# A change to a kernel

A Trainium2 kernel in raw Bass. Each change is traced through the code before it is run; then its result is given, and at the end why.

## The inputs

From the reference program:

~~~python
kernel_name = 'mk_perceiver_d2_seqx_r8_890e76'
~~~

The reference program's inputs, by name, type and shape:

~~~text
x: float32 [32, 64, 256]
ctx_512: float32 [32, 1601, 64]
L0_xattn_Wq: float32 [2048, 256]
L0_xattn_w_kc_q: float32 [16, 128, 192]
L0_xattn_w_kc_kv: float32 [16, 128, 64]
L0_xattn_W_qr: float32 [16, 192, 64]
L0_xattn_W_kr: float32 [16, 64, 64]
L0_xattn_Wo: float32 [256, 2048]
L0_attn_w_qkv: float32 [768, 256]
L0_attn_b_qkv: float32 [768]
L0_attn_w_out: float32 [256, 256]
L0_attn_b_out: float32 [256]
L0_ffn_Wr: float32 [16, 256]
L0_ffn_br: float32 [16]
L0_ffn_W1: float32 [1024, 256]
L0_ffn_W2: float32 [256, 1024]
L1_xattn_Wq: float32 [256, 256]
L1_xattn_Wkv_expand: float32 [512, 64]
L1_xattn_Wout: float32 [256, 256]
L1_attn_Wq: float32 [256, 2048]
L1_attn_bq: float32 [2048]
L1_attn_Wk: float32 [256, 128]
L1_attn_bk: float32 [128]
L1_attn_Wv: float32 [256, 128]
L1_attn_bv: float32 [128]
L1_attn_Wo: float32 [2048, 256]
L1_attn_bo: float32 [256]
L1_ffn_Wr: float32 [256, 8]
L1_ffn_We: float32 [8, 256, 256]
L1_ffn_be: float32 [8, 256]
~~~

## The kernel

This version passes the check below. Parts that the changes do not touch are left out, as marked.

~~~python
from contextlib import ExitStack
import concourse.bass as bass
from concourse import mybir
ALU = mybir.AluOpType
ACT = mybir.ActivationFunctionType
AX = mybir.AxisListType
F32 = mybir.dt.float32
F16 = mybir.dt.float16
I32 = mybir.dt.int32
P = 128
B, S, D = 32, 64, 256
L, DC = 1601, 64
H = 16
TOK = B * S
NT = TOK // P
KT = -(-L // P)
# ... lines 17 to 37 stand in the diff
SUMS_U, SPREAD_U, OUT_U = 7, 10, 15
SLOTS = [[(u, place) for u in range(FIRST_U[j], LAST_U + 1) for place in range(2) if place == 0 or u % 2 == 1] for j in range(2)]
def chunks_in(j, u, place):
    return [n for n in range(MAXES) if SLOTS[j][n * len(SLOTS[j]) // MAXES] == (u, place)]
# ... lines 42 to 44 left out
    def then(self, instruction, passed=None):
# ... lines 46 to 51 left out
def layernorm_rows(dve, steps, x_tiles, out_tiles, stats, mv, half_var, root, work, passed=None):
# ... lines 53 to 60 left out
    dve.tensor_scalar(half_var[:, 0:n], v, EPS, -0.5, ALU.add, ALU.mult)
    steps.then(dve.tensor_scalar(work[:, 0:n], v, EPS, None, ALU.add))
    steps.then(dve.tensor_scalar(root[:, 0:n].bitcast(I32), work[:, 0:n].bitcast(I32), 1, None, ALU.logical_shift_right))
    steps.then(dve.tensor_scalar(root[:, 0:n].bitcast(I32), root[:, 0:n].bitcast(I32), -1.0, float(0x5F3759DF), ALU.mult, ALU.add))
    for _ in range(3):
        steps.then(dve.tensor_tensor(work[:, 0:n], root[:, 0:n], root[:, 0:n], ALU.mult))
        steps.then(dve.tensor_tensor(work[:, 0:n], work[:, 0:n], half_var[:, 0:n], ALU.mult))
        steps.then(dve.scalar_tensor_tensor(out=root[:, 0:n], in0=work[:, 0:n], scalar=1.5, in1=root[:, 0:n], op0=ALU.add, op1=ALU.mult))
    for t in range(n):
        last = dve.tensor_scalar(out_tiles[t], x_tiles[t], mv[:, t, 0:1], root[:, t:t + 1], ALU.subtract, ALU.mult)
    return last
def part_one(nc, a, x_res, ident):
    with ExitStack() as ctx:
        def sb(name, shape, dt=F32):
            return ctx.enter_context(nc.sbuf_tensor(name, shape, dt))
# ... lines 76 to 82 stand in the diff
        sin = sb("sin", [P, KT, DC])
        raw = [sb(f"raw{j}", [P, KT, DC]) for j in range(2)]
        turned = sb("turned", [P, KT, DC])
        kv_pair = sb("kv_pair", [P, KT, 2, DC])
        kv = [sb(f"kv{j}", [P, KT, DC]) for j in range(2)]
        k_high = [sb(f"k_high{j}", [P, KEYS], F16) for j in range(2)]
        k_low = [sb(f"k_low{j}", [P, KEYS], F16) for j in range(2)]
        q_both = [sb(f"q_both{j}", [P, H, S], F16) for j in range(2)]
        q_shift = [sb(f"q_shift{j}", [P, H, S], F16) for j in range(2)]
        q_hi = sb("q_hi", [P, H // 2, P], F16)
# ... lines 93 to 110 stand in the diff
        rope_products = sem("rope_products")
        rope_done = sem("rope_done")
        const_made = sem("const_made")
        query_ready = sem("query_ready")
# ... lines 115 to 121 left out
        chunk_max = sem("chunk_max")
# ... lines 123 to 127 left out
        exp_done = sem("exp_done")
        value_done = sem("value_done")
        held_done = sem("held_done")
        sum_added = sem("sum_added")
        sum_ready = sem("sum_ready")
        inverted = sem("inverted")
        spread_ready = sem("spread_ready")
        doubled = sem("doubled")
        kv_filled = sem("kv_filled")
        norm_done = sem("norm_done")
        out_ready = sem("out_ready")
        x_added = sem("x_added")
        block = ctx.enter_context(nc.Block())
        def walk(engine, first, step):
            first()
            step(0, True, False)
            with engine.Fori(1, NT - 1) as i:
                step(i, False, False)
            step(NT - 1, False, True)
        @block.sync
        def _(sp):
# ... lines 149 to 151 left out
            sp.dma_start(pick[:, :, :], a["pick"]).then_inc(consts_in, 16)
            sp.dma_start(unpick[:, :, :], a["unpick"]).then_inc(consts_in, 16)
            for j in range(2):
                sp.dma_start(k_low[j][DC:P, :], a["k_rows"]).then_inc(consts_in, 16)
                sp.dma_start(q_shift[j][DC:P, :, :], a["q_rows"]).then_inc(consts_in, 16)
            def load(b, j):
                src = a["ctx"][bass.ds(b, 1), :, :].rearrange("a l d -> (a l) d")
                sp.dma_start(raw[j][0:FULL_P, :, :], src[0:FULL_P * KT, :].rearrange("(p t) d -> p t d", t=KT)).then_inc(keys_in[j], 16)
                sp.dma_start(raw[j][FULL_P:P, :, :], src[L - (P - FULL_P) * KT:L, :].rearrange("(p t) d -> p t d", t=KT)).then_inc(keys_in[j], 16)
# ... lines 161 to 163 left out
            def step(i, is_first, is_last):
# ... lines 165 to 167 left out
                        load(2 * i + j + 2, j)
            walk(sp, first, step)
        @block.gpsimd
        def _(pool):
# ... lines 172 to 193 stand in the diff
            def query_copy(tile):
                for piece in range(2):
                    act.wait_ge(query_ready, 2 * tile + piece + 1)
                    if not (isinstance(tile, int) and tile == 0):
                        act.wait_ge(stacked, 2 * tile)
                    act.activation(q_hi[:, 4 * piece:4 * piece + 4, :].rearrange("p a t -> p (a t)"), w_bank[piece][:, :], ACT.Copy).then_inc(query_high, 1)
            def key_copy(b, j, n):
                w = min(4 * P, KEYS - 512 * n)
                act.wait_ge(turned_ready, 4 * b + n + 1)
                act.activation(k_high[j][:, 512 * n:512 * n + w], w_bank[n % 2][:, 0:w], ACT.Copy).then_inc(key_high, 1)
            def double(b, j):
                act.wait_ge(rope_done, b + 1)
# ... lines 206 to 212 stand in the diff
                    act.wait_ge(shift_ready, 2 * b + c + 1)
                    act.activation(q_shift[j][DC:DC + 2, 8 * c:8 * c + 8, :].rearrange("p h s -> p (h s)"), w_bank[c][0:2, :], ACT.Copy).then_inc(shift_placed, 1)
            def first():
                act.wait_ge(consts_in, 16 * 9)
# ... lines 217 to 222 left out
            def step(i, is_first, is_last):
                for j in range(2):
                    b = 2 * i + j
                    ahead = not (is_last and j == 1)
# ... lines 227 to 243 stand in the diff
                            if u == 1:
                                fill_kv(b + 1, 1 - j, first_use=is_first and j == 0)
                            if u == 24:
# ... lines 247 to 257 stand in the diff
            def rope(b, j):
                dve.wait_ge(keys_in[j], 32 * ((b - j) // 2 + 1) if isinstance(b, int) else 16 * (b - j) + 32)
                if not (isinstance(b, int) and b == 0):
                    dve.wait_ge(turned_ready, 4 * b)
                    dve.wait_ge(kv_filled, b)
                dve.tensor_tensor(kv_pair[:, :, 0, :], raw[j][:, :, :], cos[:, :, :], ALU.mult).then_inc(rope_products, 1)
                dve.tensor_tensor(turned[:, :, 0:32], raw[j][:, :, 32:64], sin[:, :, 0:32], ALU.mult).then_inc(rope_products, 1)
                dve.tensor_tensor(turned[:, :, 32:64], raw[j][:, :, 0:32], sin[:, :, 32:64], ALU.mult).then_inc(rope_products, 1)
                dve.wait_ge(rope_products, 3 * b + 3)
                dve.tensor_tensor(kv_pair[:, :, 0, :], kv_pair[:, :, 0, :], turned[:, :, :], ALU.add).then_inc(rope_done, 1)
            def query_lows(tile):
                for piece in range(2):
# ... lines 270 to 272 left out
                    dve.tensor_tensor(lo, w_bank[piece][:, :], hi, ALU.subtract).then_inc(query_low, 1)
            def stack(b, j):
                if not (isinstance(b, int) and b < 2):
                    dve.wait_ge(score_ready, UNITS * (b - 1))
                dve.wait_ge(query_low, 2 * (b // 2) + 2 if isinstance(b, int) else b - j + 2)
                for e in range(2):
                    src = slice(DC * e, DC * e + DC)
                    dve.tensor_copy(q_both[j][0:DC, e::2, :], q_hi[src, :, S * j:S * j + S])
                    dve.tensor_copy(q_shift[j][0:DC, e::2, :], q_hi[src, :, S * j:S * j + S])
                    last = dve.tensor_copy(q_both[j][DC:P, e::2, :], q_lo[src, :, S * j:S * j + S])
                last.then_inc(stacked, 1)
            def key_lows(b, j):
                for n in range(4):
                    w = min(4 * P, KEYS - 512 * n)
                    dve.wait_ge(key_high, 4 * b + n + 1)
# ... lines 288 to 294 stand in the diff
                dve.wait_ge(max_steps, 2 * b + 1)
                dve.tensor_copy(neg_max2[:, :, 0], neg_max[:, :]).then_inc(max_steps, 1)
                dve.wait_ge(max_steps, 2 * b + 2)
                dve.tensor_tensor(neg_max2[:, :, 1], neg_max[:, :], neg_max2[:, :, 0], ALU.subtract).then_inc(shift_known, 1)
# ... lines 299 to 311 stand in the diff
                dve.tensor_tensor(xt, w_bank[0][:, 0:D], xt, ALU.add).then_inc(x_added, 1)
            def first():
                dve.memset(inv[:, :], 0.0).then_inc(const_made, 1)
                dve.wait_ge(consts_in, 16 * 9)
# ... lines 316 to 319 left out
                for n in range(MAXES):
# ... lines 321 to 323 left out
            def step(i, is_first, is_last):
                for j in range(2):
                    b = 2 * i + j
                    ahead = not (is_last and j == 1)
                    behind = not (is_first and j == 0)
# ... lines 329 to 332 left out
                        key_lows(b + 1, 1 - j)
                    for u in range(UNITS):
                        if ahead:
                            for n in chunks_in(j, u, 0) + chunks_in(j, u, 1):
# ... lines 337 to 344 stand in the diff
                        shift(b + 1)
                    if not is_last:
# ... lines 347 to 354 stand in the diff
            def queries(tile, after):
                for piece in range(2):
                    after(piece)
                    for pair in range(4):
                        for c in range(2):
                            h = 8 * piece + 2 * pair
                            last = pe.matmul(w_bank[piece][:, P * pair:P * pair + P],
                                             to_query[:, c, h:h + 2, :].rearrange("p h d -> p (h d)"),
                                             y_cols[:, c, bass.ds(tile * P, P)], start=(c == 0), stop=(c == 1))
                    last.then_inc(query_ready, 1)
            def turn_keys(b, j, n):
                for t in range(4 * n, min(4 * n + 4, KT)):
                    last = pe.transpose(w_bank[n % 2][:, P * (t % 4):P * (t % 4) + P],
# ... lines 368 to 379 stand in the diff
                for c in range(2):
                    for g in range(4 * c, 4 * c + 4):
# ... lines 382 to 416 stand in the diff
                queries(0, lambda piece: None)
                pe.wait_ge(doubled, 1)
                for n in range(4):
# ... lines 420 to 426 left out
                for n in range(MAXES):
# ... lines 428 to 431 left out
            def step(i, is_first, is_last):
                for j in range(2):
# ... lines 434 to 436 left out
                    behind = not (is_first and j == 0)
                    pe.wait_ge(shift_placed, 2 * b + 2)
                    for u in range(UNITS):
                        if not (is_first and j == 0 and u < 2):
                            pe.wait_ge(exp_done, UNITS * b + u - 1)
# ... lines 442 to 454 left out
                        if ahead:
                            for n in chunks_in(j, u, 0):
                                if n == 0:
                                    pe.wait_ge(stacked, nb + 1)
# ... lines 459 to 480 stand in the diff
                                    pe.wait_ge(key_high, 4 * nb + (CH * (n + 1) - 1) // 512 + 1)
                                chunk(nb, 1 - j, n)
                        if u == OUT_U and j == 0 and not is_first:
                            project(i - 1)
                        if ahead and u == 24:
# ... lines 486 to 500 stand in the diff
    with ExitStack() as ctx:
        def sb(name, shape, dt=F32):
            return ctx.enter_context(nc.sbuf_tensor(name, shape, dt))
        def sem(name):
            return ctx.enter_context(nc.semaphore(name))
        wq = sb("wq", [P, H, D])
# ... lines 507 to 513 stand in the diff
        y = sb("y", [P, 2, GT, D])
        stats = sb("stats", [P, GT, 6])
        mv = sb("mv", [P, GT, 2])
        half_var = sb("half_var", [P, GT])
        root = sb("root", [P, GT])
        work = sb("work", [P, GT])
        bank = [ctx.enter_context(nc.psum_tensor(f"fold_bank{k}", [P, 512], F32)) for k in range(8)]
        x_in = sem("x_in")
        weights_in = sem("weights_in")
# ... lines 523 to 525 left out
        rows_ready = sem("rows_ready")
        cols_ready = sem("cols_ready")
        cols_copied = sem("cols_copied")
        block = ctx.enter_context(nc.Block())
# ... lines 530 to 547 stand in the diff
                    pe.wait_ge(job_copied, n - FB + 1)
                return bank[n % FB]
            for c in range(2):
                for g in range(2):
                    out = begin()
                    for h in range(HG):
                        last = pe.matmul(out[0:96, DC * h:DC * h + DC], wqr[:, HG * g + h, 96 * c:96 * c + 96], wkr[:, HG * g + h, :], start=True, stop=True)
                    last.then_inc(job_ready, 1)
                    n += 1
            for g in range(2):
                out = begin()
                pe.wait_ge(job_copied, 4)
                for h in range(HG):
                    for c in range(2):
                        last = pe.matmul(out[:, DC * h:DC * h + DC], wkc[:, c, HG * g + h, :], qr_kr[:, c, HG * g + h, :], start=(c == 0), stop=(c == 1))
                last.then_inc(job_ready, 1)
                n += 1
            for c in range(2):
                for g in range(2):
                    out = begin()
                    pe.wait_ge(job_copied, 6)
                    for h in range(HG):
# ... lines 570 to 579 stand in the diff
            for g in range(NG):
                pe.wait_ge(rows_ready, g + 1)
                for c in range(2):
                    if g >= 2:
# ... lines 584 to 589 left out
        def _(act):
            for n, dst in enumerate(dests):
                act.wait_ge(job_ready, n + 1)
                src = bank[n % FB][0:dst.shape[0], :]
                act.activation(dst, src.rearrange("p (h d) -> p h d", d=dst.shape[-1]), ACT.Copy).then_inc(job_copied, 1)
            for g in range(NG):
                for c in range(2):
                    act.wait_ge(cols_ready, 2 * g + c + 1)
                    act.activation(y_cols[:, c, GTOK * g:GTOK * g + GTOK], bank[FB + (2 * g + c) % 4][:, :], ACT.Copy).then_inc(cols_copied, 1)
# ... lines 599 to 614 left out
HD = D // H
# ... lines 616 to 621 left out
def rank_below(dve, steps, logits, n, tri, diff, order, rank, keep, top):
    shape = [P, GT, n, n]
    flat = [t.rearrange("p t i j -> p (t i j)") for t in (diff, order)]
    steps.then(dve.tensor_tensor(diff, logits.unsqueeze(2).broadcast_to(shape), logits.unsqueeze(3).broadcast_to(shape), ALU.subtract))
    steps.then(dve.scalar_tensor_tensor(out=order.rearrange("p t i j -> p t (i j)"), in0=diff.rearrange("p t i j -> p t (i j)"), scalar=0.0,
                                        in1=tri.unsqueeze(1).broadcast_to([P, GT, n * n]), op0=ALU.is_equal, op1=ALU.mult))
    steps.then(dve.scalar_tensor_tensor(out=flat[1], in0=flat[0], scalar=0.0, in1=flat[1], op0=ALU.is_gt, op1=ALU.add))
    steps.then(dve.tensor_reduce(rank, order, AX.X, ALU.add))
    steps.then(dve.tensor_scalar(keep, rank, top - 0.5, None, ALU.is_lt))
def part_two(nc, a, out_dram, x_res, ident):
    with ExitStack() as ctx:
        def sb(name, shape, dt=F32):
            return ctx.enter_context(nc.sbuf_tensor(name, shape, dt))
        def sem(name):
            return ctx.enter_context(nc.semaphore(name))
# ... lines 637 to 643 left out
        x_wk = sb("x_wk", [DC, D])
        x_wv = sb("x_wv", [DC, D])
# ... lines 646 to 650 left out
        causal = sb("causal", [P, S])
# ... lines 652 to 658 left out
        bank = [ctx.enter_context(nc.psum_tensor(f"bank{k}", [P, 512], F32)) for k in range(8)]
# ... lines 660 to 688 left out
        ctx_first = sb("ctx_first", [DC, 2 * GT, 2, S])
        xq = sb("xq", [P, 2, GTOK])
        xk1 = sb("xk1", [P, GTOK])
        wide_k = [sb(f"wide_k{c}", [P, 2 * GT, HPC, S]) for c in range(2)]
        pair_v = sb("pair_v", [P, 2 * GT, HPC, PV])
        xs = [sb(f"xs{k}", [P, HPC, S]) for k in range(2)]
        xmax = sb("xmax", [P, 2, HPC])
        xp = [sb(f"xp{k}", [P, HPC * S]) for k in range(2)]
        xpt = [sb(f"xpt{k}", [P, 4, P]) for k in range(2)]
        xinv = sb("xinv", [P, GT, H])
# ... lines 699 to 732 left out
        spread_ready = sem("spread_ready")
# ... lines 734 to 769 left out
        block = ctx.enter_context(nc.Block())
# ... lines 771 to 792 left out
        def _(pool):
            with pool.Fori(0, NG) as g:
                def add_row(s, n):
# ... lines 796 to 798 left out
                    pool.tensor_tensor(rows, rows, att_row[s][:, :].unsqueeze(1).broadcast_to([P, GT, D]), ALU.add).then_inc(bias_added, 1)
                add_row(0, LN2 * g)
                pool.wait_ge(xk1_copied, g + 1)
                pool.tensor_tensor(wide_k[1][:, :, :, :], xk1[:, :].rearrange("p (b s) -> p b s", s=S).unsqueeze(2).broadcast_to([P, 2 * GT, HPC, S]),
                                   head_mask[:, :].unsqueeze(1).unsqueeze(3).broadcast_to([P, 2 * GT, HPC, S]), ALU.mult).then_inc(wide1_done, 1)
                for n in range(SM):
                    pool.wait_ge(xs_max, SM * g + n + 1)
                    pool.tensor_tensor(xs[n % 2][:, :, :], xs[n % 2][:, :, :], xmax[:, n % 2, :].unsqueeze(2).broadcast_to([P, HPC, S]), ALU.subtract).then_inc(xs_shifted, 1)
                add_row(1, LN2 * g + 3)
        @block.scalar
        def _(act):
            with act.Fori(0, NG) as g:
                def cols(n):
                    act.wait_ge(cols_ready, 2 * n + 1)
                    act.activation(yt[:, 0, :], bank[0][:, :], ACT.Copy).then_inc(cols_by_act, 1)
                def attention(s, n):
                    cols(LN2 * g + 3 * s)
                    lins = 4 - 2 * s
                    before = 6 * g + 4 * s
                    for c in range(lins):
                        act.wait_ge(lin_ready, before + c + 1)
                        act.activation(lin[:, c, :], bank[2 + c][:, :], ACT.Identity, bias=att_b[s][:, c:c + 1]).then_inc(lin_copied, 1)
                    act.wait_ge(att_steps, ATT_STEPS * n + 3)
                    for t in range(GT):
                        last = act.activation(att_p[:, t, :], masked[:, t, :], ACT.Exp, bias=att_shift[:, t:t + 1], scale=SCALE[s], accum_out=att_sum[:, t:t + 1])
                    last.then_inc(att_exp, 1)
                    act.wait_ge(att_turned, n + 1)
                    act.activation(att_pt[:, :], bank[1][:, :], ACT.Copy).then_inc(att_turned_copied, 1)
                attention(0, 2 * g)
                cols(LN2 * g + 1)
                for c in range(HC):
                    act.wait_ge(hidden_ready, HC * g + c + 1)
                    act.activation(hidden[:, c, :], bank[3 + c % 2][:, :], ACT.Gelu).then_inc(gelu_done, 1)
                    if c == 3:
                        act.wait_ge(keep_turned, g + 1)
                        act.activation(keep_t[:, :], bank[7][0:NB0, :], ACT.Copy).then_inc(keep_copied, 1)
                cols(LN2 * g + 2)
                for c in range(2):
                    act.wait_ge(xq_ready, 2 * g + c + 1)
                    act.activation(xq[:, c, :], bank[2 + c][:, :], ACT.Copy).then_inc(xq_copied, 1)
                act.wait_ge(xk_ready, 2 * g + 2)
                act.activation(xk1[:, :], bank[5][:, :], ACT.Copy).then_inc(xk1_copied, 1)
                for n in range(SM + 1):
                    if n < SM:
                        act.wait_ge(xs_shifted, SM * g + n + 1)
                        act.activation(xp[n % 2][:, :], xs[n % 2][:, :, :].rearrange("p h s -> p (h s)"), ACT.Exp, scale=float(HD) ** -0.5).then_inc(xp_done, 1)
                    if n >= 1:
                        act.wait_ge(xpt_ready, SM * g + n)
                        act.activation(xpt[(n - 1) % 2][:, :, :].rearrange("p a q -> p (a q)"), bank[4 + (n - 1) % 2][:, :], ACT.Copy).then_inc(xpt_copied, 1)
                act.wait_ge(xot_ready, 2 * g + 1)
                act.activation(xot[:, 0, :], bank[0][:, :], ACT.Copy).then_inc(xot_by_act, 1)
# ... lines 850 to 852 left out
                act.activation(gate[:, :, :], gate[:, :, :], ACT.Exp).then_inc(gate_exp, 1)
                act.wait_ge(gate_turned, g + 1)
                act.activation(gate_t[:, :], bank[7][0:NE, :], ACT.Copy).then_inc(gate_copied, 1)
        @block.vector
        def _(dve):
            with dve.Fori(0, NG) as g:
# ... lines 859 to 897 left out
                for c in range(HC):
                    dve.wait_ge(spread_ready, HC * g + c + 1)
                    dve.wait_ge(gelu_done, HC * g + c + 1)
                    dve.tensor_tensor(hidden[:, c, :], bank[5 + c % 2][:, :], hidden[:, c, :], ALU.mult).then_inc(hidden_masked, 1)
# ... lines 902 to 907 left out
                dve.tensor_tensor(wide_k[0][:, :, :, :], bank[4][:, :].rearrange("p (b s) -> p b s", s=S).unsqueeze(2).broadcast_to([P, 2 * GT, HPC, S]),
                                  head_mask[:, :].unsqueeze(1).unsqueeze(3).broadcast_to([P, 2 * GT, HPC, S]), ALU.mult).then_inc(wide0_done, 1)
# ... lines 910 to 915 left out
                def finish(t):
# ... lines 917 to 920 left out
                    for e in range(2):
                        last = dve.tensor_tensor(xo[:, t, :].rearrange("p (a e d) -> p a e d", e=2, d=HD)[:, :, e, :], pv[:, :, HD * e:HD * e + HD],
                                                 xinv[:, t, e::2].unsqueeze(2).broadcast_to([P, HPC, HD]), ALU.mult)
                    last.then_inc(xo_done, 1)
                for n in range(SM):
# ... lines 926 to 928 left out
                    dve.tensor_tensor(xs[n % 2][:, :, :], bank[2 + n % 2][:, :].rearrange("p (h s) -> p h s", s=S),
                                      causal[:, :].unsqueeze(1).broadcast_to([P, HPC, S]), ALU.add).then_inc(xs_masked, 1)
                    dve.wait_ge(xs_masked, SM * g + n + 1)
                    dve.tensor_reduce(xmax[:, n % 2, :], xs[n % 2][:, :, :], AX.X, ALU.max).then_inc(xs_max, 1)
# ... lines 933 to 938 left out
                for k in range(2):
                    dve.wait_ge(xout_ready, 2 * g + k + 1)
                    last = dve.tensor_tensor(x_tiles(g, 2 * k, 2), bank[2 + k][:, :], x_tiles(g, 2 * k, 2), ALU.add)
# ... lines 942 to 948 left out
                steps.then(dve.tensor_reduce(top[:, :], lg, AX.X, ALU.max))
                dve.tensor_tensor(gate[:, :, :], lg, top[:, :].unsqueeze(2).broadcast_to([P, GT, NE]), ALU.subtract).then_inc(gate_shifted, 1)
# ... lines 951 to 955 left out
                steps.then(dve.tensor_tensor(gate[:, :, :], gate[:, :, :], keep[:, :, 0:NE], ALU.mult))
                steps.then(dve.tensor_reduce(gsum[:, :], gate[:, :, :], AX.X, ALU.add))
                steps.then(dve.reciprocal(ginv[:, :], gsum[:, :]))
                steps.then(dve.tensor_tensor(gate[:, :, :], gate[:, :, :], ginv[:, :].unsqueeze(2).broadcast_to([P, GT, NE]), ALU.mult))
                for t in range(GT):
                    for e in range(NE):
# ... lines 962 to 966 left out
                        dve.scalar_tensor_tensor(out=x_tile(g, t), in0=bank[3 + e // 2][:, D * (e % 2):D * (e % 2) + D], scalar=gate[:, t, e:e + 1],
                                                 in1=x_tile(g, t), op0=ALU.mult, op1=ALU.add).then_inc(expert_added, 1)
                dve.wait_ge(expert_added, GT * NE * (g + 1))
                dve.wait_ge(gate_bias_ready, g + 1)
                for k in range(2):
                    last = dve.tensor_tensor(x_tiles(g, 2 * k, 2), bank[k][:, :], x_tiles(g, 2 * k, 2), ALU.add)
                last.then_inc(x_new, 1)
        @block.tensor
        def _(pe):
            with pe.Fori(0, NG) as g:
# ... lines 977 to 1039 left out
                for c in range(HC):
                    if c >= 2:
                        pe.wait_ge(hidden_masked, HC * g + c - 1)
                    pe.matmul(bank[5 + c % 2][:, :], spread[:, c, :], keep_t[:, :], start=True, stop=True).then_inc(spread_ready, 1)
# ... lines 1044 to 1065 left out
                for n in range(SM + 2):
                    if n < SM:
                        t, c = divmod(n, 2)
                        if n >= 2:
                            pe.wait_ge(xs_masked, SM * g + n - 1)
                        for b2 in range(2):
                            last = pe.matmul(bank[2 + n % 2][S * b2:S * b2 + S, :], xq[:, c, P * t + S * b2:P * t + S * b2 + S],
# ... lines 1073 to 1082 left out
                    if n >= 2:
                        m = n - 2
                        t, c = divmod(m, 2)
# ... lines 1086 to 1088 left out
                        for a2 in range(4):
                            pair = 4 * c + a2
                            for b2 in range(2):
                                last = pe.matmul(bank[6 + t % 2][S * b2:S * b2 + S, PV * pair:PV * pair + PV], xpt[m % 2][:, a2, S * b2:S * b2 + S],
# ... lines 1093 to 1129 left out
def fold_values(nc, a, bank, att_vo, att_row, loads):
    with ExitStack() as ctx:
        def sb(name, shape, dt=F32):
            return ctx.enter_context(nc.sbuf_tensor(name, shape, dt))
        def sem(name):
            return ctx.enter_context(nc.semaphore(name))
# ... lines 1136 to 1140 left out
        wo1 = sb("wo1", [P, H, D])
# ... lines 1142 to 1145 left out
        weights_in = sem("weights2_in")
# ... lines 1147 to 1150 left out
        block = ctx.enter_context(nc.Block())
# ... lines 1152 to 1154 left out
        def _(sp):
            for dst, name in own:
                sp.dma_start(dst, a[name]).then_inc(own_in, 16)
            for dst, name in loads:
                sp.dma_start(dst, a[name]).then_inc(weights_in, 16)
            sp.wait_ge(weights_in, 16 * len(loads))
# ... lines 1161 to 1176 left out
        def _(act):
            for s in range(2):
                act.wait_ge(joined, 2 * s + 1)
                act.activation(att_vo[s][:, :, :].rearrange("p k d -> p (k d)"), bank[2 * s][:, :], ACT.Copy).then_inc(joined_copied, 1)
        @block.vector
        def _(dve):
            dve.wait_ge(own_in, 16 * len(own))
            dve.tensor_reduce(wo1_sum[:, :], wo1[:, :, :].rearrange("p h d -> p d h"), AX.X, ALU.add).then_inc(heads_summed, 1)
            for s, bo in enumerate((bo0, bo1)):
                dve.wait_ge(joined, 2 * s + 2)
                dve.tensor_tensor(att_row[s][:, :], bank[2 * s + 1][:, 0:D], bo[:, :], ALU.add).then_inc(rows_made, 1)
def bass_perceiver_two_layers(nc, a, out):
    with ExitStack() as ctx:
        x_res = ctx.enter_context(nc.sbuf_tensor("x_res", [P, NT, D], F32))
        ident = ctx.enter_context(nc.sbuf_tensor("ident", [P, P], F32))
        part_one(nc, a, x_res, ident)
        part_two(nc, a, out, x_res, ident)
def _layouts(i):
    import numpy as np
    c = np.ascontiguousarray
    f = np.float32
    pos = np.concatenate([np.arange(FULL_P * KT).reshape(FULL_P, KT),
                          np.arange(L - (P - FULL_P) * KT, L).reshape(P - FULL_P, KT)])
    inv = (f(1.0) / (f(10000.0) ** (np.arange(0, DC, 2, dtype=f) / f(DC)))).astype(f)
    freqs = (pos[:, :, None].astype(f) * inv).astype(f)
    sin = np.repeat(np.sin(freqs), 2, axis=-1).astype(f)
    cos = np.repeat(np.cos(freqs), 2, axis=-1).astype(f)
    sin[:, :, :DC // 2] *= -1
    repeated = np.zeros((P, KT), bool)
    repeated[FULL_P:] = pos[FULL_P:] < FULL_P * KT
    k_rows = np.zeros((P - DC, KT, P), np.float16)
    k_rows[0:2] = 1
    k_rows[2] = np.where(repeated.T, -30000.0, 0.0)
    q_rows = np.zeros((P - DC, H, S), np.float16)
    q_rows[2] = 1
    out = {
# ... lines 1213 to 1219 stand in the diff
        "wqr": i["L0_xattn_W_qr"].transpose(2, 0, 1), "wkr": i["L0_xattn_W_kr"].transpose(2, 0, 1),
        "wkv": i["L0_xattn_w_kc_kv"].transpose(1, 0, 2),
        "wo": i["L0_xattn_Wo"].reshape(D, H, P).transpose(2, 1, 0),
    }
    tok = np.arange(P)
    tri = lambda n: np.broadcast_to((np.arange(n)[None, :] < np.arange(n)[:, None]).astype(f).reshape(1, n * n), (P, n * n))
    rows = lambda v: np.broadcast_to(v[None, :], (P, v.shape[0]))
    chunks = lambda w: w.reshape(2, P, -1).transpose(1, 0, 2)
    spread = np.zeros((NB0, HC, P), np.float16)
    spread[(np.arange(HF) // (HF // NB0)), np.arange(HF) // P, np.arange(HF) % P] = 1
    pair_v = np.zeros((P, 2 * GT, HPC, PV), f)
    pair_v[:S, :, :, 2 * HD] = 1
    pair_v[S:, :, :, 2 * HD + 1] = 1
    w_qkv, b_qkv = i["L0_attn_w_qkv"], i["L0_attn_b_qkv"]
    first = i["ctx_512"][:, :S, :].transpose(2, 0, 1)
    out |= {
        "att0_w": w_qkv[:2 * D].reshape(4, P, 2, P).transpose(3, 2, 0, 1), "att0_b": b_qkv[:2 * D].reshape(4, P).T,
        "att1_w": np.stack([i["L1_attn_Wv"], i["L1_attn_Wk"]]).reshape(2, 2, P, P).transpose(2, 1, 0, 3),
        "att1_b": np.stack([i["L1_attn_bv"], i["L1_attn_bk"]], axis=1),
        "wv0": w_qkv[2 * D:].reshape(2, P, D).transpose(1, 0, 2), "wo0": chunks(i["L0_attn_w_out"].T),
        "bv0": np.broadcast_to(b_qkv[2 * D:].reshape(2, P).T[:, :, None], (P, 2, P)), "bo0": rows(i["L0_attn_b_out"]),
        "wv1": i["L1_attn_Wv"].T, "wo1": i["L1_attn_Wo"].reshape(H, P, D).transpose(1, 0, 2),
        "bv1": np.broadcast_to(i["L1_attn_bv"][:, None], (P, P)), "bo1": rows(i["L1_attn_bo"]),
        "router0": chunks(i["L0_ffn_Wr"].T), "router0_b": rows(i["L0_ffn_br"]),
        "w1": chunks(i["L0_ffn_W1"].T), "w2": i["L0_ffn_W2"].T.reshape(HC, P, D).transpose(1, 0, 2),
        "x_wq": chunks(i["L1_xattn_Wq"].T), "x_wk": i["L1_xattn_Wkv_expand"][:D].T, "x_wv": i["L1_xattn_Wkv_expand"][D:].T,
        "x_wo": chunks(i["L1_xattn_Wout"].T),
        "router1": chunks(i["L1_ffn_Wr"]), "experts": i["L1_ffn_We"].reshape(NE, 2, P, D).transpose(2, 1, 0, 3), "expert_b": i["L1_ffn_be"],
        "block_mask": np.where((tok[:, None] // S) == (tok[None, :] // S), 0.0, -1e30).astype(f),
        "causal": np.where(np.arange(S)[None, :] <= (tok % S)[:, None], 0.0, -1e30).astype(f),
        "head_mask": ((tok[:, None] // HD) == np.arange(HPC)[None, :]).astype(f),
        "pair_mask": ((np.arange(D)[None, :] // HD % 2) == (tok[:, None] // S)).astype(f),
        "tri0": tri(NB0), "tri1": tri(NE), "spread": spread, "pair_v": pair_v,
        "ctx_first": np.stack([first, first], axis=2),
    }
    return {k: c(v) for k, v in out.items()}
def kernel(**inputs):
# ... lines 1257 to 1262 left out
    for name, v in _layouts({k: _np.asarray(v) for k, v in inputs.items()}).items():
        arrays[f"in_{name}"] = v
        args[name] = nc.dram_tensor(f"in_{name}", v.shape, _mybir.dt.from_np(v.dtype), kind="ExternalInput").ap()
# ... lines 1266 to 1268 left out
    return r.results[0]["out"].reshape(B, S, D)
~~~

## The check

Each version is built for the chip and then run in the instruction-level simulator with its race detector on. The run must end, and the outputs must be finite and agree with the reference within bounds. A version can fail by a data race, a semaphore race, a deadlock, NaN or inf, wrong values, a read of memory that it has not written, or a refusal by the build. The simulator fills memory that was never written with NaN and refuses most reads of bytes that still belong to an earlier tile.

## Change 1, to the kernel above

~~~diff
--- before.py
+++ after.py
@@ -17,21 +17,18 @@
 KEYS = KT * P
 FULL_P = L // KT
 QC = H * S
-PAIRS = 2 * (-(-KT // 2))
+HH = H // 2
 UNITS = 2 * KT
 CH = 416
 NCH = KEYS // CH
 QT = QC // P
 MAXES = QT * NCH
-RING = PAIRS // 2
+MR = 3
+RING = 7
 GT = 4
 NG = NT // GT
 GTOK = GT * P
 EPS = 1e-5
-def pair_of(u):
-    return divmod(u, 2) if u < UNITS - 2 else (PAIRS - 2 + u - (UNITS - 2), 0)
-def units_through(k):
-    return min(2 * k + 2, UNITS - 2) + max(0, k - (PAIRS - 3))
 FIRST_U = (5, 6)
 LAST_U = 22
 TURN_U = (1, 2)
@@ -76,7 +73,7 @@
         def sem(name):
             return ctx.enter_context(nc.semaphore(name))
         to_query = sb("to_query", [P, 2, H, DC])
-        to_out = sb("to_out", [P, H, D])
+        to_out = sb("to_out", [P, HH, D])
         y_cols = sb("y_cols", [P, 2, TOK])
         fold(nc, a, x_res, ident, to_query, to_out, y_cols)
         cos = sb("cos", [P, KT, DC])
@@ -93,18 +90,18 @@
         q_lo = sb("q_lo", [P, H // 2, P], F16)
         ident16 = sb("ident16", [P, P], F16)
         pick = sb("pick", [P, QT, QT])
-        unpick = sb("unpick", [P, QT, P])
+        unpick = sb("unpick", [P, QT // 2, P])
         maxes = sb("maxes", [P, QT, NCH])
         neg_max = sb("neg_max", [P, QT])
         neg_max2 = sb("neg_max2", [P, QT, 2], F16)
         probs = [sb(f"probs{r}", [P, 2, 512]) for r in range(RING)]
-        sums = [sb(f"sums{j}", [P, 2, 2, 512]) for j in range(2)]
-        held = sb("held", [P, 2, 512])
+        sums = [sb(f"sums{j}", [P, 2, 512]) for j in range(2)]
+        held = sb("held", [P, 512])
         inv = sb("inv", [P, P])
-        mixed = sb("mixed", [P, H, 2, S])
+        mixed = sb("mixed", [P, HH, 2, S])
         s_bank = [ctx.enter_context(nc.psum_tensor(f"s_bank{k}", [P, 512], F32)) for k in range(2)]
-        m_bank = [ctx.enter_context(nc.psum_tensor(f"m_bank{k}", [P, 512], F32)) for k in range(2)]
-        v_bank = [ctx.enter_context(nc.psum_tensor(f"v_bank{k}", [P, 512], F32)) for k in range(2)]
+        m_bank = [ctx.enter_context(nc.psum_tensor(f"m_bank{k}", [P, 512], F32)) for k in range(MR)]
+        v_bank = ctx.enter_context(nc.psum_tensor("v_bank", [P, 512], F32))
         w_bank = [ctx.enter_context(nc.psum_tensor(f"w_bank{k}", [P, 512], F32)) for k in range(2)]
         consts_in = sem("consts_in")
         keys_in = [sem(f"keys_in{j}") for j in range(2)]
@@ -172,22 +169,16 @@
             def step(i, is_first, is_last):
                 for j in range(2):
                     b = 2 * i + j
-                    done = PAIRS * b
-                    for k in range(2, PAIRS):
-                        tp, half = divmod(k, 2)
-                        pool.wait_ge(exp_done, UNITS * b + units_through(k))
-                        if tp == 1:
+                    for k in range(1, KT):
+                        pool.wait_ge(exp_done, UNITS * b + 2 * k + 2)
+                        if k == 1:
                             if not is_first:
                                 pool.wait_ge(sum_ready, b - 1)
-                            op = pool.tensor_tensor(sums[j][:, half, :, :], probs[half][:, :, :], probs[k % RING][:, :, :], ALU.add)
+                            before = probs[0]
                         else:
-                            pool.wait_ge(sum_added, done + k - 3)
-                            w = 2 if 2 * tp + 1 < KT else 1
-                            op = pool.tensor_tensor(sums[j][:, half, 0:w, :], sums[j][:, half, 0:w, :], probs[k % RING][:, 0:w, :], ALU.add)
-                        op.then_inc(sum_added, 1)
-                        if k >= PAIRS - 2:
-                            pool.wait_ge(sum_added, done + (PAIRS - 3 if half == 0 else PAIRS - 1))
-                            pool.tensor_tensor(sums[j][:, half, 0, :], sums[j][:, half, 0, :], sums[j][:, half, 1, :], ALU.add).then_inc(sum_added, 1)
+                            pool.wait_ge(sum_added, (KT - 1) * b + k - 1)
+                            before = sums[j]
+                        pool.tensor_tensor(sums[j][:, :, :], before[:, :, :], probs[k % RING][:, :, :], ALU.add).then_inc(sum_added, 1)
             walk(pool, lambda: None, step)
         @block.scalar
         def _(act):
@@ -206,7 +197,7 @@
                 act.activation(kv_pair[:, :, 1, :], kv_pair[:, :, 0, :], ACT.Copy).then_inc(doubled, 1)
             def fill_kv(b, j, first_use=False):
                 if not first_use:
-                    act.wait_ge(value_done, PAIRS * (b - 1))
+                    act.wait_ge(value_done, KT * (b - 1))
                 act.activation(kv[j][:, :, :], kv_pair[:, :, 0, :], ACT.Copy).then_inc(kv_filled, 1)
             def shift_copy(b, j):
                 for c in range(2):
@@ -227,17 +218,16 @@
                     if ahead:
                         double(b + 1, 1 - j)
                     for u in range(UNITS):
-                        k, t2 = pair_of(u)
+                        k, half = divmod(u, 2)
                         act.wait_ge(score_ready, UNITS * b + u + 1)
-                        if t2 == 0 and not (is_first and j == 0 and k < RING):
-                            act.wait_ge(value_done, PAIRS * b + k - RING + 1)
+                        if half == 0 and not (is_first and j == 0 and k < RING):
+                            act.wait_ge(value_done, KT * b + k - RING + 1)
                             kk = k - RING
                             bb = b
                             if kk < 0:
-                                kk, bb = kk + PAIRS, b - 1
-                            done = kk + 1 if kk < 2 else (kk if kk == PAIRS - 1 else kk - 1)
-                            act.wait_ge(sum_added, PAIRS * bb + done)
-                        act.activation(probs[k % RING][:, t2, :], s_bank[u % 2][:, :], ACT.Exp).then_inc(exp_done, 1)
+                                kk, bb = kk + KT, b - 1
+                            act.wait_ge(sum_added, (KT - 1) * bb + max(kk, 1))
+                        act.activation(probs[k % RING][:, half, :], s_bank[u % 2][:, :], ACT.Exp).then_inc(exp_done, 1)
                         if ahead:
                             if j == 1 and u == 1:
                                 query_copy(i + 1)
@@ -247,11 +237,10 @@
                                 shift_copy(b + 1, 1 - j)
                             if 0 <= u - TURN_U[j] < 4:
                                 key_copy(b + 1, 1 - j, u - TURN_U[j])
-                    for half in range(2):
-                        act.wait_ge(value_done, PAIRS * (b + 1))
-                        if not (is_first and j == 0):
-                            act.wait_ge(norm_done, 2 * b)
-                        act.activation(held[:, half, :], v_bank[half][:, :], ACT.Copy).then_inc(held_done, 1)
+                    act.wait_ge(value_done, KT * (b + 1))
+                    if not (is_first and j == 0):
+                        act.wait_ge(norm_done, b)
+                    act.activation(held[:, :], v_bank[:, :], ACT.Copy).then_inc(held_done, 1)
             walk(act, first, step)
         @block.vector
         def _(dve):
@@ -288,7 +277,7 @@
                     dve.tensor_tensor(k_low[j][0:DC, 512 * n:512 * n + w], w_bank[n % 2][0:DC, 0:w], k_high[j][0:DC, 512 * n:512 * n + w], ALU.subtract).then_inc(key_low, 1)
             def chunk(b, n):
                 dve.wait_ge(chunk_ready, MAXES * b + n + 1)
-                dve.tensor_reduce(maxes[:, n // NCH, n % NCH:n % NCH + 1], m_bank[n % 2][:, 0:CH], AX.X, ALU.max).then_inc(chunk_max, 1)
+                dve.tensor_reduce(maxes[:, n // NCH, n % NCH:n % NCH + 1], m_bank[n % MR][:, 0:CH], AX.X, ALU.max).then_inc(chunk_max, 1)
             def shift(b):
                 dve.wait_ge(chunk_max, MAXES * (b + 1))
                 dve.tensor_reduce(neg_max[:, :], maxes[:, :, :], AX.X, ALU.max, negate=True).then_inc(max_steps, 1)
@@ -299,13 +288,13 @@
             def invert(b):
                 dve.wait_ge(sum_ready, b + 1)
                 dve.reciprocal(inv[0:QT, :], w_bank[0][0:QT, 0:P]).then_inc(inverted, 1)
-            def normalise(b, j, half, tile):
-                dve.wait_ge(spread_ready, 2 * b + half + 1)
-                dve.wait_ge(held_done, 2 * b + half + 1)
-                if j == 0 and not (isinstance(b, int) and b == 0) and half == 0:
+            def normalise(b, j, tile):
+                dve.wait_ge(spread_ready, b + 1)
+                dve.wait_ge(held_done, b + 1)
+                if j == 0 and not (isinstance(b, int) and b == 0):
                     dve.wait_ge(out_ready, tile)
-                dve.tensor_tensor(mixed[:, 8 * half:8 * half + 8, j, :], held[:, half, :].rearrange("p (h s) -> p h s", h=8),
-                                  w_bank[half][:, :].rearrange("p (h s) -> p h s", h=8), ALU.mult).then_inc(norm_done, 1)
+                dve.tensor_tensor(mixed[:, :, j, :], held[:, :].rearrange("p (h s) -> p h s", h=HH),
+                                  w_bank[1][:, :].rearrange("p (h s) -> p h s", h=HH), ALU.mult).then_inc(norm_done, 1)
             def add_out(tile):
                 dve.wait_ge(out_ready, tile + 1)
                 xt = x_res[:, bass.ds(tile, 1), :].rearrange("p a d -> p (a d)")
@@ -337,8 +326,8 @@
                                 chunk(b + 1, n)
                         if behind and u == SUMS_U:
                             invert(b - 1)
-                        if behind and u in (SPREAD_U, SPREAD_U + 1):
-                            normalise(b - 1, 1 - j, u - SPREAD_U, i)
+                        if behind and u == SPREAD_U:
+                            normalise(b - 1, 1 - j, i)
                         if u == OUT_U and j == 0 and not is_first:
                             add_out(i - 1)
                     if ahead:
@@ -347,8 +336,7 @@
                         rope(b + 2, j)
             walk(dve, first, step)
             invert(B - 1)
-            for half in range(2):
-                normalise(B - 1, 1, half, NT - 1)
+            normalise(B - 1, 1, NT - 1)
             add_out(NT - 1)
         @block.tensor
         def _(pe):
@@ -368,12 +356,12 @@
                                         kv_pair[:, t, :, :].rearrange("p a d -> p (a d)"), ident[:, :])
                 last.then_inc(turned_ready, 1)
             def chunk(b, j, n, first_batch=False):
-                if n >= 2:
-                    pe.wait_ge(chunk_max, MAXES * b + n - 1)
+                if n >= MR:
+                    pe.wait_ge(chunk_max, MAXES * b + n - MR + 1)
                 elif not first_batch:
-                    pe.wait_ge(chunk_max, MAXES * b + n - 1)
+                    pe.wait_ge(chunk_max, MAXES * b)
                 g, c = divmod(n, NCH)
-                pe.matmul(m_bank[n % 2][:, 0:CH], q_both[j][:, 2 * g:2 * g + 2, :].rearrange("p h s -> p (h s)"),
+                pe.matmul(m_bank[n % MR][:, 0:CH], q_both[j][:, 2 * g:2 * g + 2, :].rearrange("p h s -> p (h s)"),
                           k_high[j][:, CH * c:CH * c + CH], start=True, stop=True).then_inc(chunk_ready, 1)
             def shift_rows(b, j):
                 pe.wait_ge(shift_known, b + 1)
@@ -382,35 +370,30 @@
                         last = pe.matmul(w_bank[c][0:2, P * (g % 4):P * (g % 4) + P], neg_max2[:, g, :], ident16[:, :], start=True, stop=True)
                     last.then_inc(shift_ready, 1)
             def score(b, j, u):
-                k, t2 = pair_of(u)
-                tp, half = divmod(k, 2)
-                t = 2 * tp + t2
+                t, half = divmod(u, 2)
                 keys = slice(P * t, P * t + P)
                 cols = slice(8 * half, 8 * half + 8)
                 pe.matmul(s_bank[u % 2][:, :], k_high[j][:, keys], q_both[j][:, cols, :].rearrange("p h s -> p (h s)"), start=True, stop=False)
                 pe.matmul(s_bank[u % 2][:, :], k_low[j][:, keys], q_shift[j][:, cols, :].rearrange("p h s -> p (h s)"), start=False, stop=True).then_inc(score_ready, 1)
-            def values(b, j, k):
-                tp, half = divmod(k, 2)
-                for t2 in range(2):
-                    t = 2 * tp + t2
-                    if t < KT:
-                        last = pe.matmul(v_bank[half][DC * t2:DC * t2 + DC, :], kv[j][:, t, :], probs[k % RING][:, t2, :],
-                                         start=(tp == 0), stop=(t + 2 >= KT))
+            def values(b, j, t):
+                for half in range(2):
+                    last = pe.matmul(v_bank[DC * half:DC * half + DC, :], kv[j][:, t, :], probs[t % RING][:, half, :],
+                                     start=(t == 0), stop=(t == KT - 1))
                 last.then_inc(value_done, 1)
             def add_keys(b, j):
-                pe.wait_ge(sum_added, PAIRS * (b + 1))
+                pe.wait_ge(sum_added, (KT - 1) * (b + 1))
                 for g in range(QT):
-                    last = pe.matmul(w_bank[0][0:QT, 0:P], pick[:, g, :], sums[j][:, g // 4, 0, P * (g % 4):P * (g % 4) + P], start=(g == 0), stop=(g == QT - 1))
+                    last = pe.matmul(w_bank[0][0:QT, 0:P], pick[:, g, :], sums[j][:, g // 4, P * (g % 4):P * (g % 4) + P], start=(g == 0), stop=(g == QT - 1))
                 last.then_inc(sum_ready, 1)
-            def spread_inverse(b, half):
+            def spread_inverse(b):
                 pe.wait_ge(inverted, b + 1)
-                for g in range(4):
-                    last = pe.matmul(w_bank[half][:, P * g:P * g + P], unpick[:, 4 * half + g, :], inv[:, :], start=True, stop=True)
+                for g in range(QT // 2):
+                    last = pe.matmul(w_bank[1][:, P * g:P * g + P], unpick[:, g, :], inv[:, :], start=True, stop=True)
                 last.then_inc(spread_ready, 1)
             def project(tile):
-                pe.wait_ge(norm_done, 4 * tile + 4)
-                for h in range(H):
-                    last = pe.matmul(w_bank[0][:, 0:D], mixed[:, h, :, :].rearrange("p j s -> p (j s)"), to_out[:, h, :], start=(h == 0), stop=(h == H - 1))
+                pe.wait_ge(norm_done, 2 * tile + 2)
+                for h in range(HH):
+                    last = pe.matmul(w_bank[0][:, 0:D], mixed[:, h, :, :].rearrange("p j s -> p (j s)"), to_out[:, h, :], start=(h == 0), stop=(h == HH - 1))
                 last.then_inc(out_ready, 1)
             def first():
                 pe.wait_ge(consts_in, 16 * 9)
@@ -459,22 +442,22 @@
                                 if n < NCH:
                                     pe.wait_ge(key_high, 4 * nb + (CH * (n + 1) - 1) // 512 + 1)
                                 chunk(nb, 1 - j, n)
-                        k = pair_of(u)[0]
-                        if (u < UNITS - 2 and u % 2 == 1 and k >= 1) or u >= UNITS - 2:
-                            pe.wait_ge(exp_done, UNITS * b + units_through(k - 1))
-                            if k - 1 < 2 and behind:
-                                pe.wait_ge(held_done, 2 * b)
-                            if k - 1 == 0:
+                        t = u // 2
+                        if u % 2 == 1 and t >= 1:
+                            pe.wait_ge(exp_done, UNITS * b + 2 * t)
+                            if t == 1:
+                                if behind:
+                                    pe.wait_ge(held_done, b)
                                 pe.wait_ge(kv_filled, b + 1)
-                            values(b, j, k - 1)
+                            values(b, j, t - 1)
                         if behind and u == SUMS_U:
                             if ahead:
                                 pe.wait_ge(key_low, 4 * nb + 3)
                             add_keys(b - 1, 1 - j)
-                        if behind and u in (SPREAD_U, SPREAD_U + 1):
+                        if behind and u == SPREAD_U:
                             if ahead:
                                 pe.wait_ge(key_low, 4 * nb + 4)
-                            spread_inverse(b - 1, u - SPREAD_U)
+                            spread_inverse(b - 1)
                         if ahead:
                             for n in chunks_in(j, u, 1):
                                 if n < NCH:
@@ -486,15 +469,14 @@
                             if j == 0 and not is_first:
                                 pe.wait_ge(x_added, i)
                             elif behind:
-                                pe.wait_ge(norm_done, 2 * b)
+                                pe.wait_ge(norm_done, b)
                             shift_rows(nb, 1 - j)
                     pe.wait_ge(exp_done, UNITS * (b + 1))
-                    values(b, j, PAIRS - 1)
+                    values(b, j, KT - 1)
             walk(pe, first, step)
-            pe.wait_ge(norm_done, 2 * (B - 1))
+            pe.wait_ge(norm_done, B - 1)
             add_keys(B - 1, 1)
-            for half in range(2):
-                spread_inverse(B - 1, half)
+            spread_inverse(B - 1)
             project(NT - 1)
 def fold(nc, a, x_res, ident, to_query, to_out, y_cols):
     HG = 8
@@ -507,7 +489,7 @@
         wkc = sb("wkc", [96, 2, H, P])
         wqr = sb("wqr", [DC, H, 192])
         wkr = sb("wkr", [DC, H, DC])
-        wkv = sb("wkv", [P, H, 2, DC])
+        wkv = sb("wkv", [P, H, DC])
         wo = sb("wo", [P, H, D])
         qr_kr = sb("qr_kr", [96, 2, H, DC])
         kc_kr = sb("kc_kr", [P, H, DC])
@@ -530,18 +512,18 @@
         dests = [qr_kr[:, c, HG * g:HG * g + HG, :] for c in range(2) for g in range(2)]
         dests += [kc_kr[:, HG * g:HG * g + HG, :] for g in range(2)]
         dests += [to_query[:, c, HG * g:HG * g + HG, :] for c in range(2) for g in range(2)]
-        dests += [to_out[:, 2 * g:2 * g + 2, :] for g in range(HG)]
+        dests += [to_out[:, 2 * g:2 * g + 2, :] for g in range(HH // 2)]
         FB = 4
         @block.sync
         def _(sp):
             sp.dma_start(ident[:, :], a["ident"]).then_inc(x_in, 16)
             sp.dma_start(x_res[:, :, :], a["x"].rearrange("(t p) d -> p t d", p=P)).then_inc(x_in, 16)
             for dst, name in ((wqr[:, :, :], "wqr"), (wkr[:, :, :], "wkr"), (wkc[:, :, :, :], "wkc"), (wq[:, :, :], "wq"),
-                              (wkv[:, :, 0, :], "wkv"), (wkv[:, :, 1, :], "wkv"), (wo[:, :, :], "wo")):
+                              (wkv[:, :, :], "wkv"), (wo[:, :, :], "wo")):
                 sp.dma_start(dst, a[name]).then_inc(weights_in, 16)
         @block.tensor
         def _(pe):
-            pe.wait_ge(weights_in, 16 * 7)
+            pe.wait_ge(weights_in, 16 * 6)
             n = 0
             def begin():
                 if n >= FB:
@@ -570,10 +552,12 @@
                         last = pe.matmul(out[:, DC * h:DC * h + DC], wq[:, HG * g + h, P * c:P * c + P], kc_kr[:, HG * g + h, :], start=True, stop=True)
                     last.then_inc(job_ready, 1)
                     n += 1
-            for g in range(HG):
+            for g in range(HH // 2):
                 out = begin()
-                for h in range(2):
-                    last = pe.matmul(out[:, D * h:D * h + D], wkv[:, 2 * g + h, :, :].rearrange("p a d -> p (a d)"), wo[:, 2 * g + h, :], start=True, stop=True)
+                for h in range(2 * g, 2 * g + 2):
+                    for half in range(2):
+                        last = pe.matmul(out[DC * half:DC * half + DC, D * (h - 2 * g):D * (h - 2 * g) + D],
+                                         wkv[:, HH * half + h, :], wo[:, HH * half + h, :], start=True, stop=True)
                 last.then_inc(job_ready, 1)
                 n += 1
             pe.wait_ge(x_in, 32)
@@ -1213,7 +1197,7 @@
         "x": i["x"].reshape(TOK, D), "ctx": i["ctx_512"],
         "cos": cos, "sin": sin, "k_rows": k_rows.reshape(P - DC, KEYS), "q_rows": q_rows,
         "pick": np.broadcast_to(np.eye(QT, dtype=f)[None], (P, QT, QT)),
-        "unpick": np.concatenate([np.broadcast_to(np.eye(QT, dtype=f)[:, :, None], (QT, QT, P)), np.zeros((P - QT, QT, P), f)]),
+        "unpick": np.concatenate([np.repeat(np.eye(QT, dtype=f).reshape(QT, 2, QT // 2).transpose(0, 2, 1), DC, axis=2), np.zeros((P - QT, QT // 2, P), f)]),
         "ident": np.eye(P, dtype=f), "ident16": np.eye(P, dtype=np.float16),
         "wq": i["L0_xattn_Wq"].reshape(H, P, D).transpose(1, 0, 2),
         "wkc": i["L0_xattn_w_kc_q"].reshape(H, P, 2, 96).transpose(3, 2, 0, 1),
~~~

### Trace

1. The hunks in order (KT = 13, UNITS = 26, MAXES = 32, old PAIRS = 14).
- Constants: `HH` = 8, `MR` = 3, `RING` = 7; `pair_of` and `units_through` removed.
- `to_out` [P,8,D]; `unpick` [P,4,P]; `sums` [P,2,512]; `held` [P,512]; `mixed` [P,8,2,S]; three `m_bank`, one `v_bank`.
- Pool: 12 adds per batch into `sums[j]`; `exp_done`, `sum_ready`, `sum_added`.
- ACT: `fill_kv` count; exp ring over `probs`; one `held` copy.
- DVE: `m_bank[n % MR]`; one `normalise` reading `w_bank[1]`.
- PE: `chunk`, `score`, `values`, `add_keys`, `spread_inverse`, `project`, loop waits, tail.
- `fold`: `wkv` [P,H,DC], six weight DMAs, four `to_out` jobs.
- Host: `unpick` layout.

2. Space. PSUM: 2 s + 3 m + 1 v + 2 w = 8 banks of 8. Every changed SBUF tensor shrinks; `probs` stays at 7.

3. New counts per batch: `exp_done` 26, `value_done` 13, `sum_added` 12, and 1 each for `held_done`, `spread_ready`, `norm_done`. PE calls `values(t-1)` at u = 3, 5, …, 25 (tiles 0 to 11), then `values(KT-1)`: 13 increments.

4. The `probs` ring. Slot is k % 7; with 13 tiles, batch b uses slots 0-6, then 0-5. Within a batch, k = 7 reuses slot 0: the waits are `value_done` ≥ 13b+1 (tile 0) and `sum_added` ≥ 12b + max(0,1) = 12b+1, the add k = 1 that reads `probs[0]` and `probs[1]`. k = 12: `value_done` ≥ 13b+6 (tile 5), `sum_added` ≥ 12b+5 (add k = 5 is the fifth). Correct.

Does the ring survive the batch boundary, given 13 is not a multiple of 7? At k = 0 of batch b, slot 0 last held tile 7 of b-1. The printed wait is `value_done` ≥ 13b-6 = 13(b-1)+7, which covers tiles 0 to 6 only; tile 7 needs 13(b-1)+8. Likewise kk = -7+13 = 6 gives `sum_added` ≥ 12(b-1)+6, while the add of tile 7 is number 7. In general for k = 0..5 the previous occupant is tile k+7 and the waits cover tile k+6: one short on both semaphores. k = 6 follows tile 6 of b-1, with waits 13b and 12(b-1)+12, more than enough.

5. Does another line cover the PE reader? ACT ends batch b-1 with `act.wait_ge(value_done, KT * (b + 1))`, which is 13b for that batch, before any exp of batch b. All `values` reads of b-1 are complete. That half closes.

6. Does anything cover the Pool reader? Pool's add k of batch b-1 reads `probs[k % RING]`. ACT's exp at (b, k) waits for adds up to k+6 of b-1; add k+7 reads the slot being overwritten. For b = 1, k = 0: ACT waits `sum_added` ≥ 6 and writes `probs[0][:, 0, :]`, while add 7 reads `probs[0]` and raises the count to 7.
Indirect routes from Pool to ACT: Pool increments only `sum_added`. Its printed waiters are Pool itself, ACT's ring wait, and PE's `add_keys`. `add_keys(b-1)` with wait 12b stands at `u == SUMS_U` = 7 of batch b. ACT's exp u waits `score_ready` ≥ 26b+u+1; PE's score for u ≥ 8 follows that wait in its stream, so k ≥ 4 is covered. Exps u = 0 to 7 (k = 0..3) are preceded on PE only by `add_keys(b-2)`, whose wait of 12(b-1) says nothing about batch b-1. For b = 1 there is no earlier `add_keys` at all. DVE never waits on `sum_added` in printed lines. PE lines 442 to 454 are left out; they are untouched by a diff that rescaled every `sum_added` count.
In time, add 7 depends on `exp_done` ≥ 16 and the exp at (1,0) comes ten exps later. A Pool add over 1024 fp32 costs about 2.2 µs by the figures in the Trainium skill, GPSIMD Engine Reference (4497 ns at N=2048), against roughly 1.2 µs for two exps, so Pool may truly lag. Either way no semaphore orders ACT's write after Pool's read: a write-after-read race on `probs[0..3]`, first at b = 1, u = 0.

7. Pool's own chain. k = 1 waits `exp_done` ≥ 26b+4 (tiles 0 and 1) and `sum_ready` ≥ b-1 (`add_keys(b-2)` read `sums[j]`). k = 12 waits 26b+26 and `sum_added` ≥ 12b+11, its predecessor. No cycle: ACT at (b,7) needs 12b+1, and Pool's k = 1 needs `add_keys(b-2)`, issued in batch b-1.

8. `m_bank` ring. n = 3 waits `chunk_max` ≥ 32b+1 (chunk 0, same bank); n = 31 waits 32b+29 (chunk 28, bank 1). 32 is not a multiple of 3, but n < 3 waits the full `MAXES * b`. DVE's chunks of batch b-1 need `chunk_ready` from earlier PE work, so the stronger wait can be met.

9. `v_bank`. Half 0 writes partitions 0-63, half 1 partitions 64-127, each `start=(t == 0)`. The Trainium skill, PSUM — Partial Sum Buffer, says a first matmul clears bits only in the quadrants it writes, so the two groups stay independent. Overwrite at t = 0 waits `held_done` ≥ b; ACT's copy waits `value_done` ≥ 13(b+1) and `norm_done` ≥ b for `held`. PE reaches `normalise(b-1)`'s producer at u = 10 of batch b, before ACT's end-of-batch wait. `fill_kv(b+1)` waits 13b, all reads of `kv[1-j]` by b-1.

10. `w_bank[1]`. `spread_inverse` waits `key_low` ≥ 4nb+4, the read of n = 3 in `w_bank[1]`, itself after ACT's `key_copy`. Next writer `shift_rows` at u = 24 waits `norm_done` ≥ b, or for j = 0 `x_added` ≥ i, raised at u = 15 after `project(i-1)` waited `norm_done` ≥ 2i = b. In the tail, `norm_done` ≥ 31 precedes the spread. `project` waits 2·tile+2, both batches of the tile; its `w_bank[0]` write follows `invert` through the `inverted` wait.

11. Values. `held` partition 64·half+d, column (h,s), is head 8·half+h. `inv` row r = 4·half+g holds heads 2r, 2r+1. `unpick[k, g, m]` = eye[k, 4·(m//64)+g] after reshape (8,2,4), transpose, repeat by 64; shape (8,4,128) joins zeros (120,4,128). Output partition m, block g, receives row 4·half+g: heads 8·half+2g, +1. This matches. `to_out[64·half+d, h]` = `wkv[:, 8·half+h]`ᵀ `wo[:, 8·half+h]`, and `project` contracts both halves over 8 heads. `dests` has 14 jobs, equal to PE's 4+2+4+4; `weights_in` 96 matches six DMAs. Every fold matmul is start and stop, at output partition 0 or 64, and together they fill 128 × 512 before ACT's copy.

12. Weighing. Shapes, banks, counts and arithmetic hold, and no wait is unreachable. The one fault is the ring carried across the batch boundary: the `sum_added` wait is one add short for k = 0..3, with no printed line closing it. The missing order exists on every schedule, and is met at batch 1, exp u = 0, writing `probs[0]` against Pool's add 7 of batch 0. Wrong sums would follow only if Pool lags and would come later. The forecast is a data race on `probs`.

Verdict before the run: it fails with a data race (chance of passing: 7 in 100).

### Result

The version failed with a data race.

~~~text
RaceCondition: Single-core race (core 0)
WRITE(probs0) without proper synchronization with prior op READ(probs0) which is Pool instruction #12, but this WRITE is only synchronized with Pool instructions through #11.
Prior Instruction I-534 :  PL TensorTensor wait:S[sum_added]>=6 out=[dt.float32@sums0_set:[[1024, 128], [1, 1024]]] in=[dt.float32@sums0_set:[[1024, 128], [1, 1024]], dt.float32@probs0_set:[[1024, 128], [1, 1024]]] op=AluOpType.add  update:S[sum_added]++1
Current Instruction I-950 : ACT Activation wait:S[sum_added]>=6 out=[dt.float32@probs0_set:[[1024, 128], [1, 512]]] in=[dt.float32@s_bank0_set:[[512, 128], [1, 512]], 0, 1, 0] func=ActivationFunctionType.Exp  update:S[exp_done]++1
~~~

## Trying a fix

Steps 4 and 6 found this. I-950 is ACT's exp at b = 1, k = 0; its `sum_added` ≥ 6 misses Pool instruction #12, I-534, which waits for that same 6 and then reads `probs0`. The carry `kk + KT` is at fault; `value_done` carries the same shortfall.

~~~diff
--- before.py
+++ after.py
@@ -222,9 +222,9 @@
                         act.wait_ge(score_ready, UNITS * b + u + 1)
                         if half == 0 and not (is_first and j == 0 and k < RING):
-                            act.wait_ge(value_done, KT * b + k - RING + 1)
                             kk = k - RING
                             bb = b
                             if kk < 0:
-                                kk, bb = kk + KT, b - 1
+                                kk, bb = k + (KT - 1 - k) // RING * RING, b - 1
+                            act.wait_ge(value_done, KT * bb + kk + 1)
                             act.wait_ge(sum_added, (KT - 1) * bb + max(kk, 1))
                         act.activation(probs[k % RING][:, half, :], s_bank[u % 2][:, :], ACT.Exp).then_inc(exp_done, 1)
~~~

For k = 0 to 5 the carried tile becomes k + 7, and for k = 6 it is 6, so both waits name the last tile in the slot. At b = 1, k = 0 they ask for `sum_added` 7 and `value_done` 8. The largest, 12(b-1)+12 and 13b, depend only on exps of batch b-1, so no cycle appears. No space changes. A second fault hidden behind the race, perhaps in a left-out line, is the remaining risk; a pass is likely. Chance of passing: 88 in 100.

The patched version passed the check.

The pass confirms that the race on `probs` is gone; the patched version was not run on a chip. The patch cures the fault and gives up no part of the change. The forecast's "depend only on exps of batch b-1" is false: from the third batch on, Pool's first add of a batch also waits `pool.wait_ge(sum_ready, b - 1)`, with `b` its own batch, and before the first `values` of a batch PE waits for `kv_filled` and, after the first batch, for `held_done`. For batch b-1 all of these are raised by work issued before batch b, so the conclusion that no cycle appears stands. The `value_done` line was not tested alone, and step 5 already covered that reader.

## Why change 1 failed

A slot's writer must be ordered after every other engine's read of what the slot last held, by its own wait or by another one. In the passing kernel PAIRS = 14 was twice RING, so `kk + PAIRS` named the true occupant of the slot.

The Trainium skill, "Trainium Architecture — The Big Picture", states that engines synchronize only through semaphores, so a chip is exposed too: if Pool lags, the softmax sums take the next batch's probabilities (not run).

The trace in hindsight. Steps 4 and 6 decided it. One sentence of step 11 is false as worded: not every fold matmul is start and stop, since the jobs that fill `kc_kr` accumulate with `start=(c == 0), stop=(c == 1)`, and the `qr_kr` jobs write only `out[0:96, ...]`. It holds for the changed `to_out` jobs, and the verdict did not depend on it. Step 6 rested on left-out PE lines holding no `sum_added` wait that would close the gap; the message bears this out for u = 0. Its claim that k ≥ 4 is covered rests on left-out lines too, since the call of `score` is not printed. Its remark that Pool "may truly lag" was an estimate and stays not run, as do the races on `probs[1]` to `probs[3]`. The pass of the patched version supports the conclusions of steps 7 to 11 on the changed parts, for the simulator.

To carry over. When a change alters the number of items per batch, or the number of slots, in a ring indexed `k % RING` that restarts each batch, recompute which item last held each slot across the batch boundary, and check for each reader of that item separately that this wait count, or another wait, orders the new write after it.
